# A change to a kernel

A Trainium2 kernel in raw Bass. Each change is traced through the code before it is run; then its result is given, and at the end why.

## The inputs

The reference program's inputs, by name, type and shape:

~~~text
x: float32 [2, 2048, 512]
ctx_768: float32 [2, 77, 384]
L0_xattn_norm_g: float32 [512]
L0_xattn_norm_b: float32 [512]
L0_xattn_tnorm_g: float32 [384]
L0_xattn_tnorm_b: float32 [384]
L0_xattn_Wq: float32 [512, 512]
L0_xattn_bq: float32 [512]
L0_xattn_Wk: float32 [384, 512]
L0_xattn_bk: float32 [512]
L0_xattn_Wv: float32 [384, 512]
L0_xattn_bv: float32 [512]
L0_ffn_U1: float32 [512, 128]
L0_ffn_V1: float32 [128, 2048]
L0_ffn_b1: float32 [2048]
L0_ffn_U2: float32 [2048, 128]
L0_ffn_V2: float32 [128, 512]
L0_ffn_b2: float32 [512]
~~~

## The kernel

This version passes the check below. Parts that the changes do not touch are left out, as marked.

~~~python
from contextlib import ExitStack
import concourse.bass as bass
from concourse import mybir
ALU = mybir.AluOpType
ACT = mybir.ActivationFunctionType
AX = mybir.AxisListType
F32 = mybir.dt.float32
F32R = mybir.dt.float32r
F16 = mybir.dt.float16
BF16 = mybir.dt.bfloat16
P = 128
EPS = 1e-5
HEADS = 16
MAX_AHEAD = 4
LAG = 3
DMA = 16
def at_least(eng, sem, value):
    if isinstance(value, int) and value <= 0:
        return
    eng.wait_ge(sem, value)
def xattn_ffn(nc, x, ctx, norm_g, norm_b, tnorm_g, tnorm_b, Wq, bq, Wk, bk, Wv, bv,
              U1, V1, b1, U2, V2, b2, out):
    B, T, D = x.shape
    N, L = ctx.shape[1], ctx.shape[2]
    HD = D // HEADS
    RANK, F = V1.shape
    assert D == 512 and RANK == P and HD == 32
    DC, LC, FC = D // P, L // P, F // P
    TB = 512
    TT = TB // P
    BLOCKS = B * T // TB
    PER_B = T // TB
    G = HEADS // 4
    J = 4
    KS = 3 * HD + 2
    VW = HD + 1
    HALF = HEADS // 2
    SCALE = float(HD) ** -0.5
    xf = x.rearrange("b t d -> (b t) d")
    of = out.rearrange("b t d -> (b t) d")
    with ExitStack() as stack:
        def sb(name, shape, dt=F32):
            return stack.enter_context(nc.sbuf_tensor(name, shape, dt))
        def psum(name):
            return stack.enter_context(nc.psum_tensor(name, [P, 512], F32))
        def sem(name):
            return stack.enter_context(nc.semaphore(name))
# ... lines 48 to 52 left out
        bqs = sb("bqs", [P, DC])
        b1s = sb("b1s", [P, FC])
        q_bias = sb("q_bias", [P, DC])
# ... lines 56 to 63 left out
        xt = sb("xt", [P, 2, DC, TB], F32R)
# ... lines 65 to 67 left out
        qs = sb("qs", [P, J, G, TB], F32R)
        pt = xn[0:N]
        pw = sb("pw", [P, 2, HEADS * TB], F16)
# ... lines 71 to 85 left out
        sc = [psum(f"sc{i}") for i in range(2)]
        dv = [psum(f"dv{i}") for i in range(4)]
        key_banks = [dv[0], dv[1], dv[2], sc[0]]
        t1_second_banks = [pair[0], sc[1], pair[1], dv[2]]
# ... lines 90 to 94 left out
        k_dram = nc.dram_tensor("k_dram", (2, P, G, B, N), F32, kind="Internal").ap()
        v_dram = nc.dram_tensor("v_dram", (B, N, HEADS * 3 * VW), BF16, kind="Internal").ap()
        raw = pw[:, :, :].rearrange("p a f -> p (a f)").bitcast(F32)
        offset = [0]
        def stage(rows, cols, parts):
            a = raw[:, offset[0]:offset[0] + rows * cols].rearrange("p (c n) -> p c n", c=rows)
            offset[0] += rows * cols
            return a
        wq_raw = stage(DC, D, P)
        wk_raw = stage(LC, D, P)
# ... lines 105 to 109 left out
        qflat = ql[:, :, :].rearrange("p g t -> p (g t)")
        c_raw = qflat[0:N, 0:B * L].rearrange("p (b l) -> p b l", b=B)
        c_nrm = qflat[0:N, B * L:2 * B * L].rearrange("p (b l) -> p b l", b=B)
        v2_raw = ytmp[:, 1, :]
        other = raw[0:N, DC * D:DC * D + HEADS * 3 * VW // 2]
        v_other = other.bitcast(BF16).rearrange("n (h i w) -> n h i w", h=HEADS, i=3)
        vf = raw[0:N, DC * D + HEADS * 3 * VW // 2:DC * D + HEADS * 3 * VW // 2 + D]
        vecs = 2 * B * L
        ng, nb, tg, tb, bks = (qflat[:, vecs + 4 * i:vecs + 4 * i + n] for i, n in enumerate((DC, DC, LC, LC, DC)))
        kf = ytmp[:, 0, 0:B * N]
        k_hl = qs[:, 0:G, 0:2, 0:B * N]
        bv_all = b2_all[0:N, :]
        x_in = sem("x_in"); x1_in = sem("x1_in"); out_done = sem("out_done")
        ctx_in = sem("ctx_in"); kv_vec_in = sem("kv_vec_in"); vec_in = sem("vec_in"); row_in = sem("row_in")
        wq_in = sem("wq_in"); wk_in = sem("wk_in"); wv_in = sem("wv_in"); v1_in = sem("v1_in"); ffn_in = sem("ffn_in")
        k_saved = sem("k_saved"); v_saved = sem("v_saved"); v_other_saved = sem("v_other_saved")
        ks_in = sem("ks_in"); kbd_in = sem("kbd_in"); vs_in = sem("vs_in")
        q_in = sem("q_in"); ql_in = sem("ql_in"); ql_last_in = sem("ql_last_in"); m_in = sem("m_in")
        consts = sem("consts"); cleared = sem("cleared"); const_step = sem("const_step")
        setup_pe = sem("setup_pe"); setup_dve = sem("setup_dve"); setup_step = sem("setup_step")
# ... lines 130 to 137 left out
        norm1 = sem("norm1")
# ... lines 139 to 143 left out
        m_red = sem("m_red"); m_hi = sem("m_hi"); m_lo = sem("m_lo")
        dve_waited = sem("dve_waited"); pool_waited = sem("pool_waited")
        LN1_STEPS, LN2_STEPS = 9, 6
        PH = HEADS - HEADS // 4
        PROLOGUE_PAIR, PROLOGUE_DV = 3 * 4, TT * G + TT
        FFN_WEIGHTS = 4
        Q_DMAS, QL_DMAS, K_DMAS, KBD_DMAS = 2 * J, J, 3 * J, J
        KEYS_DONE = LC + 1 + G
        class Turn:
            def __init__(self, k, has_next=True, has_x=True):
                self.k, self.has_next, self.has_x = k, has_next, has_x
                if has_next:
                    p0 = PROLOGUE_PAIR + 14 * k
                    self.q = [p0, p0 + 1, p0 + 2, p0 + 7]
                    self.t2, self.pu1 = p0 + 3, p0 + 8
                    self.pu2 = p0 + 10 if has_x else p0 + 9
                    self.t1 = [p0 + 9, p0 + 11, p0 + 12, p0 + 13]
                    self.x_use = p0 - DC
                else:
                    p0 = PROLOGUE_PAIR + 14 * k - 4
                    self.t2, self.pu1, self.pu2 = p0, p0 + 4, p0 + 5
                d0 = PROLOGUE_DV + 32 * k
                self.pv, self.sa, self.mt = d0, d0 + 8, d0 + 24
                self.v2 = d0 + 28 if has_next else d0 + 8
                self.sb, self.v1 = 32 * k, 32 * k + 16
                self.norm2 = TT // 2 * (k + 1)
        first = Turn(0)
        last_x = Turn(BLOCKS - 2, has_x=False)
        last = Turn(BLOCKS - 1, has_next=False, has_x=False)
        def run(eng, body):
            body(first)
            with eng.Fori(1, BLOCKS - 2) as k:
                body(Turn(k))
            body(last_x)
            body(last)
        T1_FIRST, Q_FIRST, T1_SECOND = 0, 4, 8
        block = stack.enter_context(nc.Block())
        @block.sync
        def _(sp):
            def tokens(ap, j):
                return ap[bass.ds(j * TB, TB), :].rearrange("(t p) d -> p t d", p=P)
            def load_keys(batch):
                for row, part in ((0, 0), (HD, 0), (2 * HD, 1)):
                    for j in range(J):
                        sp.dma_start(ks[row:row + HD, j].bitcast(F32),
                                     k_dram[part, HD * j:HD * (j + 1), :, bass.ds(batch, 1), :]
                                     .rearrange("d g b n -> d g (b n)")).then_inc(ks_in, DMA)
            def load_diagonal(batch):
                for j in range(J):
                    sp.dma_start(kbd[HD * j:HD * (j + 1), :, N * j:N * (j + 1)].bitcast(F32),
                                 k_dram[0, HD * j:HD * (j + 1), :, bass.ds(batch, 1), :]
                                 .rearrange("d g b n -> d g (b n)")).then_inc(kbd_in, DMA)
            def stack_low(a, b, done):
                for j in range(J):
                    sp.dma_start(qs[HD:2 * HD, j, a:b].bitcast(F32),
                                 ql[HD * j:HD * (j + 1), a:b].bitcast(F32)).then_inc(done, DMA)
            def stack_high():
                for row in (0, 2 * HD):
                    for j in range(J):
                        sp.dma_start(qs[row:row + HD, j].bitcast(F32),
                                     qh[HD * j:HD * (j + 1)].bitcast(F32)).then_inc(q_in, DMA)
            def stack_max():
                for part in range(2):
                    sp.dma_start(qs[3 * HD + part:3 * HD + part + 1].bitcast(F32)
                                 .rearrange("p j g t -> p (j g) t"),
                                 mrow[HEADS * part:HEADS * (part + 1), :]).then_inc(m_in, DMA)
            sp.dma_start(c_raw, ctx.rearrange("b n l -> n b l")).then_inc(ctx_in, DMA)
            sp.dma_start(xn[:], tokens(xf, 0)).then_inc(x_in, DMA)
            for dst, src in ((tg, tnorm_g), (tb, tnorm_b), (bks, bk)):
                sp.dma_start(dst, src).then_inc(kv_vec_in, DMA)
            for dst, src in ((ng, norm_g), (nb, norm_b), (bqs[:], bq), (b1s[:], b1)):
                sp.dma_start(dst, src).then_inc(vec_in, DMA)
            sp.dma_start(wq_raw, Wq.rearrange("(c p) n -> p c n", p=P)).then_inc(wq_in, DMA)
            sp.dma_start(wk_raw, Wk.rearrange("(c p) n -> p c n", p=P)).then_inc(wk_in, DMA)
            sp.dma_start(wv_raw, Wv.rearrange("(c p) n -> p c n", p=P)).then_inc(wv_in, DMA)
            sp.dma_start(bv_all, bv.rearrange("(a d) -> a d", a=1).to_broadcast([N, D])).then_inc(row_in, DMA)
            sp.dma_start(u1_raw, U1.rearrange("(c p) n -> p c n", p=P)).then_inc(ffn_in, DMA)
            sp.dma_start(v2_raw, V2).then_inc(ffn_in, DMA)
            sp.dma_start(u2_raw, U2.rearrange("(c p) n -> p c n", p=P)).then_inc(ffn_in, DMA)
            sp.dma_start(v1_raw, V1).then_inc(v1_in, DMA)
            sp.wait_ge(pair_full, T1_FIRST + DC)
            sp.dma_start(xn[:], tokens(xf, 1)).then_inc(x_in, DMA)
            sp.wait_ge(setup_dve, KEYS_DONE)
            sp.wait_ge(cleared, 2)
            for j in range(J):
                sp.dma_start(kbd[HD * j:HD * (j + 1), :, N * j:N * (j + 1)].bitcast(F32),
                             k_hl[HD * j:HD * (j + 1), :, 0, 0:N].bitcast(F32)).then_inc(kbd_in, DMA)
            for row, part in ((0, 0), (HD, 0), (2 * HD, 1)):
                for j in range(J):
                    sp.dma_start(ks[row:row + HD, j].bitcast(F32),
                                 k_hl[HD * j:HD * (j + 1), :, part, 0:N].bitcast(F32)).then_inc(ks_in, DMA)
            for part in range(2):
                sp.dma_start(k_dram[part].rearrange("p g b n -> p g (b n)"),
                             k_hl[:, :, part, :].bitcast(F32)).then_inc(k_saved, DMA)
            sp.wait_ge(pair_lo, Q_FIRST + G)
            sp.wait_ge(kbd_in, DMA * KBD_DMAS)
            sp.wait_ge(ks_in, DMA * K_DMAS)
            sp.wait_ge(k_saved, DMA * 2)
            stack_low(0, G, ql_in)
            stack_high()
            sp.wait_ge(setup_dve, KEYS_DONE + 1)
            sp.dma_start(v_dram[1], v_other.rearrange("n h i w -> n (h i w)")).then_inc(v_other_saved, DMA)
            sp.wait_ge(dv_free, PROLOGUE_DV)
            stack_max()
            sp.wait_ge(setup_dve, KEYS_DONE + B)
            sp.dma_start(v_dram[0], vs[:].rearrange("n h i w -> n (h i w)")).then_inc(v_saved, DMA)
            sp.dma_start(b2_all[:], b2.rearrange("(a d) -> a d", a=1).to_broadcast([P, D])).then_inc(row_in, DMA)
            def body(t):
                k = t.k
                if t is not first:
                    sp.wait_ge(out_done, DMA * k)
                else:
                    sp.wait_ge(v_saved, DMA)
                    sp.wait_ge(v_other_saved, DMA)
                    sp.wait_ge(w_lo, FFN_WEIGHTS)
                sp.dma_start(x1[:], tokens(xf, k)).then_inc(x1_in, DMA)
                if t.has_next:
                    sp.wait_ge(dv_full, t.pv)
                    load_diagonal((k + 1) // PER_B)
                    sp.wait_ge(sc_full, t.sb + HEADS)
                    load_keys((k + 1) // PER_B)
                    sp.wait_ge(dv_full, t.pv + 2 * TT)
                    sp.dma_start(vs[:].rearrange("n h i w -> n (h i w)"),
                                 v_dram[bass.ds((k + 1) // PER_B, 1)].rearrange("b n f -> (b n) f")
                                 ).then_inc(vs_in, DMA)
                    sp.wait_ge(pair_lo, t.q[1] + 1)
                    stack_low(0, G // 2, ql_in)
                if t.has_x:
                    sp.wait_ge(pair_full, t.t2 + DC)
                    sp.dma_start(xn[:], tokens(xf, k + 2)).then_inc(x_in, DMA)
                if t.has_next:
                    sp.wait_ge(pair_lo, t.q[G - 1] + 1)
                    stack_low(G // 2, G, ql_last_in)
                    stack_high()
                    sp.wait_ge(dv_free, t.mt + TT)
                    stack_max()
                sp.wait_ge(dv_free, t.v2 + TT)
                sp.dma_start(tokens(of, k), x1[:]).then_inc(out_done, DMA)
# ... lines 282 to 284 left out
        def _(pe):
            def three(o, w, m, first_pass, last_pass, low_done=None, low_count=0):
                pe.matmul(o, w(0), m(0), start=first_pass, stop=False)
                pe.matmul(o, w(1), m(0), start=False, stop=False)
                if low_done is not None:
                    pe.wait_ge(low_done, low_count)
                return pe.matmul(o, w(0), m(1), start=False, stop=last_pass)
            def pair_bank(use, u):
                at_least(pe, pair_lo, use - 1)
                return pair[u % 2]
            def dv_bank(use, u):
                at_least(pe, dv_free, use - 3)
                return dv[u % 4]
            def turn_x(bank, c, tiles=range(TT)):
                for tt in tiles:
                    mm = pe.transpose(bank[:, P * tt:P * (tt + 1)], xn[:, tt, P * c:P * (c + 1)], ident[:])
                return mm
            def project_q(use, g, c, bank, x_use):
                if g == 0:
                    pe.wait_ge(pair_hi, x_use + c + 1)
                mm = three(bank[:], lambda i: wq[:, i, c, P * g:P * (g + 1)],
                           lambda i: xt[:, i, c, :], c == 0, c == DC - 1,
                           pair_lo if g == 0 else None, x_use + c + 1)
                if c == DC - 1:
                    mm.then_inc(pair_full, 1)
            def max_pass(use, s):
                g, tt = divmod(s, TT)
                bank = dv_bank(use + s, s)
                pe.matmul(bank[:, 0:J * N], qh[:, g, P * tt:P * (tt + 1)], kbd[:, g, :],
                          start=True, stop=True).then_inc(dv_full, 1)
            def turn_max(use, blk):
                pe.wait_ge(m_lo, blk + 1)
                at_least(pe, dv_free, use - 3)
                for tt in range(TT):
                    mm = pe.transpose(dv[0][0:2 * HEADS, P * tt:P * (tt + 1)], msp[:, tt, :], ident[:])
                mm.then_inc(dv_full, TT)
            def scores(t, h):
                g, j = divmod(h, J)
                if t.has_next and h < 3:
                    chunk = (None, 0, 1)[h] if t is first else (1, 0, 2)[h]
                    if chunk is not None:
                        pe.wait_ge(pair_lo, t.x_use + chunk + 1)
                at_least(pe, sc_done, t.sb + h - 2)
                bank = score_banks[h % 3]
                if h == 0:
                    pe.wait_ge(q_in, DMA * Q_DMAS * (t.k + 1))
                    pe.wait_ge(ql_in, DMA * QL_DMAS * (t.k + 1))
                    at_least(pe, ql_last_in, DMA * QL_DMAS * t.k)
                    pe.wait_ge(m_in, DMA * 2 * (t.k + 1))
                    pe.wait_ge(ks_in, DMA * K_DMAS * (t.k + 1))
                pe.matmul(bank[0:N, :], ks[:, j, g, :], qs[0:KS, j, g, :],
                          start=True, stop=True).then_inc(sc_full, 1)
            def weights_values(t, half, tt, h):
                o = dv[tt][:, VW * (h - HALF * half):VW * (h - HALF * half + 1)]
                w = [pw[0:N, i, TB * h + P * tt:TB * h + P * (tt + 1)] for i in range(2)]
                terms = [(0, 0), (0, 1), (0, 2), (1, 0), (1, 1)]
                for n, (i, v) in enumerate(terms):
                    mm = pe.matmul(o, w[i], vs[:, h, v, :], start=(n == 0), stop=(n == len(terms) - 1))
                return mm
            def weights_ready(t, h):
                pe.wait_ge(pl_odd if h % 2 else pl_even, HALF * t.k + h // 2 + 1)
            def output_rows(t, tt):
                if t.has_next and tt == TT - 1:
                    pe.wait_ge(dv_free, t.mt + TT)
                bank = dv[(tt + 1) % TT]
                rows = slice(P * tt, P * (tt + 1))
                pe.matmul(bank[:], mid[:, 0, rows], v2[:, 0, :], start=True, stop=False)
                pe.matmul(bank[:], mid[:, 0, rows], v2[:, 1, :], start=False, stop=False)
                if tt == 0:
                    pe.wait_ge(pair_lo, t.pu2 + 1)
                pe.matmul(bank[:], mid[:, 1, rows], v2[:, 0, :], start=False, stop=True).then_inc(dv_full, 1)
            pe.wait_ge(consts, 1)
            pe.wait_ge(setup_step, 1)
            for c in range(LC):
                for b in range(B):
                    mm = pe.transpose(dv[c][:, N * b:N * (b + 1)], c_nrm[:, b, P * c:P * (c + 1)], ident[0:N, 0:N])
                mm.then_inc(setup_pe, 1)
            pe.wait_ge(wq_in, DMA)
            pe.wait_ge(vec_in, DMA * 4)
            for g in range(G):
                for c in range(DC):
                    mm = pe.matmul(dv[3][:, g:g + 1], wq_raw[:, c, P * g:P * (g + 1)], nb[:, c:c + 1],
                                   start=(c == 0), stop=(c == DC - 1))
            mm.then_inc(setup_pe, 1)
            pe.wait_ge(wk_in, DMA)
            pe.wait_ge(setup_dve, LC)
            for g in range(G):
                for c in range(LC):
                    mm = pe.matmul(key_banks[g][:, 0:B * N], wk_raw[:, c, P * g:P * (g + 1)], c_t[:, c, :],
                                   start=(c == 0), stop=(c == LC - 1))
                mm.then_inc(setup_pe, 1)
            def values(b, bank):
                for c in range(LC):
                    mm = pe.matmul(bank[0:N, :], c_t[:, c, N * b:N * (b + 1)], wv_raw[:, c, :],
                                   start=(c == 0), stop=(c == LC - 1))
                mm.then_inc(setup_pe, 1)
            pe.wait_ge(norm1, TT)
            for c in range(DC):
                turn_x(pair_bank(T1_FIRST + c, c), c).then_inc(pair_full, 1)
            for g in range(G):
                if g == 0:
                    pe.wait_ge(wq_lo, 1)
                if g == 1:
                    pe.wait_ge(wv_in, DMA)
                    values(1, sc[1])
                for c in range(DC):
                    if c == 0:
                        pair_bank(Q_FIRST + g, g)
                    project_q(Q_FIRST + g, g, c, pair[g % 2], T1_FIRST)
            pe.wait_ge(pair_hi, Q_FIRST + G)
            pe.wait_ge(kbd_in, DMA * KBD_DMAS)
            pe.wait_ge(setup_dve, KEYS_DONE + 1)
            for s in range(TT * G):
                max_pass(0, s)
                if s in (8, 10, 12):
                    if s == 8:
                        pe.wait_ge(norm1, TT * 2)
                        pe.wait_ge(pair_lo, Q_FIRST + G)
                    c = (s - 8) // 2
                    turn_x(t1_second_banks[c], c).then_inc(pair_full, 1)
            turn_max(TT * G, 0)
            values(0, dv[1])
            turn_x(t1_second_banks[3], 3).then_inc(pair_full, 1)
            pe.wait_ge(w_lo, 2)
            def body(t):
                k = t.k
                for h in range(HEADS):
                    if t is first and h == HALF:
                        pe.wait_ge(v_other_saved, DMA)
                        pe.wait_ge(w_lo, 3)
                        pe.wait_ge(setup_dve, KEYS_DONE + B)
                    scores(t, h)
                    if h < HALF:
                        if t.has_next and h in (2, 4, 6, 7):
                            if h == 2:
                                pe.wait_ge(pair_lo, t.x_use + DC)
                            project_q(t.q[0], 0, (2, 4, 6, 7).index(h), q_banks[0], t.x_use)
                    else:
# ... lines 423 to 427 left out
                        for tt in range(TT):
                            mm = weights_values(t, 0, tt, h - HALF)
                            if h == HEADS - 1:
                                mm.then_inc(dv_full, 1)
                if t.has_next:
                    pe.wait_ge(sc_done, t.sb + HEADS - 2)
                    for c in range(DC):
                        project_q(t.q[1], 1, c, q_banks[1], t.x_use)
# ... lines 436 to 517 left out
        def _(act):
            def high(use, bank, o, bias=None):
                act.wait_ge(pair_full, use + 1)
                if bias is None:
                    act.activation(o, bank[:], ACT.Copy).then_inc(pair_hi, 1)
                else:
                    act.activation(o, bank[:], ACT.Identity, bias=bias).then_inc(pair_hi, 1)
            def load_table(func, n):
                at_least(act, tables_in, n)
                act.activation(tables[:], mhalf[:, 0:1], func).then_inc(tables_in, 1)
            def normalise(tt):
                act.activation(xn[:, tt, :], xn[:, tt, :], ACT.Identity, bias=ln1[:, 5, tt:tt + 1],
                               scale=ln1[:, 4, tt:tt + 1]).then_inc(norm1, 1)
            act.wait_ge(wq_in, DMA)
            act.wait_ge(vec_in, DMA * 4)
            for c in range(DC):
                act.activation(wq[:, 0, c, :], wq_raw[:, c, :], ACT.Identity, scale=ng[:, c:c + 1]).then_inc(wq_hi, 1)
            act.wait_ge(ln1_step, LN1_STEPS)
            for tt in range(TT // 2, TT):
                normalise(tt)
            for c in range(DC):
                high(T1_FIRST + c, pair[c % 2], xt[:, 0, c, :])
            act.wait_ge(setup_dve, LC + 1)
            for g in range(G):
                high(Q_FIRST + g, pair[g % 2], qh[:, g, :], q_bias[:, g:g + 1])
                if g == 0:
                    act.wait_ge(ffn_in, DMA * 3)
                    act.copy(u1[:, 0], u1_raw).then_inc(w_hi, 1)
                    act.copy(v2[:, 0], v2_raw).then_inc(w_hi, 1)
# ... lines 547 to 556 left out
            def body(t):
                k = t.k
                for h in range(HEADS):
                    act.wait_ge(sc_full, t.sb + h + 1)
                    at_least(act, pl_odd if h % 2 else pl_even, HALF * k + (h - 4) // 2 + 1)
                    ins = act.activation(pt[:, h % 4, :], score_banks[h % 3][0:N, :], ACT.Exp)
                    if h % 4 == 0:
                        ins = act.activation(pw[0:N, 0, TB * h:TB * (h + 1)], score_banks[h % 3][0:N, :], ACT.Exp)
                    ins.then_inc(sc_done, 1)
                    if t.has_next and h == 7:
                        act.wait_ge(q_in, DMA * Q_DMAS * (k + 1))
                        high(t.q[0], q_banks[0], qh[:, 0, :], q_bias[:, 0:1])
                load_table(ACT.Gelu_apprx_tanh, 2 * k + 1)
                if t.has_next:
                    high(t.q[1], q_banks[1], qh[:, 1, :], q_bias[:, 1:2])
                act.wait_ge(ln2_step, LN2_STEPS * k + 4)
                for tt in range(2):
                    act.activation(xn[:, tt, :], x1[:, tt, :], ACT.Identity, bias=ln2[:, 3, tt:tt + 1],
                                   scale=ln2[:, 1, tt:tt + 1]).then_inc(norm2_act, 1)
                if t.has_next:
                    high(t.q[2], q_banks[2], qh[:, 2, :], q_bias[:, 2:3])
                for c in range(DC):
                    high(t.t2 + c, t2_banks[c], x1t[:, 0, c, :])
                if t.has_next:
                    high(t.q[3], q_banks[3], qh[:, 3, :], q_bias[:, 3:4])
                high(t.pu1, pair[0], mid[:, 0, :])
                if t.has_next:
                    act.wait_ge(ql_in, DMA * QL_DMAS * (k + 2))
                for f in range(FC):
                    act.wait_ge(sc_full, t.v1 + f + 1)
                    if t.has_next and f == G // 2:
                        act.wait_ge(ql_last_in, DMA * QL_DMAS * (k + 1))
                    if f >= 4:
                        act.wait_ge(u2_done, (FC - 1) * k + f - 3)
                    ins = act.activation(ql[:, f % 4, :], hidden_banks[f % 3][:], ACT.Gelu_apprx_tanh,
                                         bias=b1s[:, f:f + 1])
                    if f % 2 == 0:
                        ins = act.activation(x1t[:, 0, f % 4, :], hidden_banks[f % 3][:], ACT.Gelu_apprx_tanh,
                                             bias=b1s[:, f:f + 1])
                    ins.then_inc(sc_done, 1)
                    if t.has_x and f in (FC - 4, FC - 3):
                        if f == FC - 4:
                            act.wait_ge(ln1_step, LN1_STEPS * (k + 3))
                        normalise(f - (FC - 4))
                if t.has_x:
                    high(t.t1[0], t1_banks[0], xt[:, 0, 0, :])
                high(t.pu2, pair[1], mid[:, 0, :])
                if t.has_next:
                    load_table(ACT.Exp, 2 * k + 2)
                if t.has_x:
                    for c in range(1, DC):
                        high(t.t1[c], t1_banks[c], xt[:, 0, c, :])
            run(act, body)
        @block.vector
        def _(dve):
            def low(use, bank, o, hi, bias=None):
                dve.wait_ge(pair_hi, use + 1)
                if bias is None:
                    dve.tensor_tensor(o, bank[:], hi.bitcast(F32), ALU.subtract).then_inc(pair_lo, 1)
                else:
                    dve.scalar_tensor_tensor(out=o, in0=bank[:], scalar=bias, in1=hi.bitcast(F32),
                                             op0=ALU.add, op1=ALU.subtract).then_inc(pair_lo, 1)
            def stats(src, st, mv, part, done, n):
                for tt in range(TT):
                    ins = dve.bn_stats(st[:, tt, :], src[:, tt, :])
                ins.then_inc(part, 1)
                dve.wait_ge(part, n + 1)
                dve.nop().then_inc(dve_waited, 1)
                for tt in range(TT):
                    ins = dve.bn_aggr(mv[:, tt, :], st[:, tt, :])
                ins.then_inc(done, 1)
            def reduce_max(use, s):
                g, tt = divmod(s, TT)
                dve.wait_ge(dv_full, use + s + 1)
                o = mneg[:, tt, :].rearrange("p (j g) -> p j g", j=J)[:, :, g]
                dve.tensor_reduce(o, dv[s % 4][:, 0:J * N].rearrange("p (j n) -> p j n", j=J), AX.X, ALU.max,
                                  negate=True).then_inc(dv_free, 1)
            def split_max(blk, use):
                dve.wait_ge(dv_free, use)
                hi, lo = msp[:, :, 0:HEADS], msp[:, :, HEADS:2 * HEADS]
                dve.tensor_copy(hi.bitcast(F32R), mneg).then_inc(m_hi, 1)
                dve.wait_ge(m_hi, blk + 1)
                dve.tensor_tensor(lo.bitcast(F32R), mneg, hi, ALU.subtract).then_inc(m_lo, 1)
            def save_max(blk, use):
                at_least(dve, m_in, DMA * 2 * blk)
                dve.wait_ge(dv_full, use + TT)
                dve.tensor_copy(mrow, dv[0][0:2 * HEADS, :]).then_inc(dv_free, TT)
# ... lines 644 to 648 left out
            for b in range(B):
                ins = dve.bn_aggr(mv2[0:N, b, :], st2[0:N, b, 0, :])
            ins.then_inc(ctx_stats, 1)
            dve.wait_ge(ctx_coef, 2)
            for b in range(B):
                ins = dve.tensor_scalar(c_nrm[:, b, :], c_raw[:, b, :], mv2[0:N, b, 0:1], ln2[0:N, 1, b:b + 1],
                                        ALU.subtract, ALU.mult)
            ins.then_inc(setup_step, 1)
            dve.wait_ge(x_in, DMA)
            stats(xn, st1, mv1, st1_part, st1_done, 0)
            dve.wait_ge(kv_vec_in, DMA * 3)
            for c in range(LC):
                dve.wait_ge(setup_pe, c + 1)
                dve.tensor_scalar(c_t[:, c, :], dv[c][:, 0:B * N], tg[:, c:c + 1], tb[:, c:c + 1],
                                  ALU.mult, ALU.add).then_inc(setup_dve, 1)
            for c in range(DC):
                dve.wait_ge(wq_hi, c + 1)
                ins = dve.scalar_tensor_tensor(out=wq[:, 1, c, :], in0=wq_raw[:, c, :], scalar=ng[:, c:c + 1],
                                               in1=wq[:, 0, c, :].bitcast(F32), op0=ALU.mult, op1=ALU.subtract)
            ins.then_inc(wq_lo, 1)
            dve.wait_ge(setup_pe, LC + 1)
            dve.tensor_tensor(q_bias[:], dv[3][:, 0:DC], bqs[:], ALU.add).then_inc(setup_dve, 1)
            for c in range(DC):
                low(T1_FIRST + c, pair[c % 2], xt[:, 1, c, :], xt[:, 0, c, :])
            for g in range(G):
                dve.wait_ge(setup_pe, LC + 1 + g + 1)
                dve.wait_ge(setup_dve, LC + 1 + g)
                dve.tensor_scalar(kf, key_banks[g][:, 0:B * N], bks[:, g:g + 1], SCALE,
                                  ALU.add, ALU.mult).then_inc(m_red, 1)
                dve.wait_ge(m_red, 2 * g + 1)
                dve.tensor_copy(k_hl[:, g, 0, :], kf).then_inc(m_red, 1)
                dve.wait_ge(m_red, 2 * g + 2)
                dve.tensor_tensor(k_hl[:, g, 1, :], kf, k_hl[:, g, 0, :].bitcast(F32), ALU.subtract).then_inc(setup_dve, 1)
            def values(b):
                n = B - 1 - b
                step = 2 * G + 6 * n
                if n == 0:
                    dve.wait_ge(row_in, DMA)
                    dve.wait_ge(cleared, 3)
                dve.wait_ge(setup_pe, LC + 1 + G + n + 1)
                dve.tensor_tensor(vf, (dv[1] if b == 0 else sc[1])[0:N, :], bv_all, ALU.add).then_inc(m_red, 1)
                rest = vf.rearrange("n (h d) -> n h d", h=HEADS)
                for i in range(3):
                    part = (vs if b == 0 else v_other)[:, :, i, 0:HD]
                    dve.wait_ge(m_red, step + 2 * i + 1)
                    dve.tensor_copy(part, rest).then_inc(m_red, 1)
                    dve.wait_ge(m_red, step + 2 * i + 2)
                    if i < 2:
                        dve.tensor_tensor(rest, rest, part, ALU.subtract).then_inc(m_red, 1)
                dve.nop().then_inc(setup_dve, 1)
            for g in range(G):
                low(Q_FIRST + g, pair[g % 2], ql[:, g, :].bitcast(F32R), qh[:, g, :], q_bias[:, g:g + 1])
                if g == 0:
                    values(1)
                if g == 1:
                    dve.wait_ge(x_in, DMA * 2)
                    stats(xn, st1, mv1, st1_part, st1_done, 1)
            dve.wait_ge(w_lo, 2)
            for s in range(TT * G):
                reduce_max(0, s)
            split_max(0, TT * G)
            save_max(0, TT * G)
            for c in range(DC):
                low(T1_SECOND + c, t1_second_banks[c], xt[:, 1, c, :], xt[:, 0, c, :])
                if c == 2:
                    values(0)
            def output_rows(blk, use, tt):
                if tt == 0:
                    dve.wait_ge(x1_b2, TT * (blk + 1))
                dve.wait_ge(dv_full, use + tt + 1)
                dve.tensor_tensor(x1[:, tt, :], dv[(tt + 1) % TT][:], x1[:, tt, :], ALU.add).then_inc(dv_free, 1)
            def divide(t, half, tt):
                bank = dv[tt][:, 0:HALF * VW].rearrange("p (h w) -> p h w", w=VW)
                u = TT * half + tt
                dve.wait_ge(dv_full, t.pv + u + 1)
                dve.reciprocal(rinv[:, tt % 2, :], bank[:, :, HD]).then_inc(rinv_done, 1)
                dve.wait_ge(rinv_done, 2 * TT * t.k + u + 1)
                dve.tensor_tensor(y_half[tt].rearrange("p (h d) -> p h d", d=HD), bank[:, :, 0:HD],
                                  rinv[:, tt % 2, :].unsqueeze(2).to_broadcast([P, HALF, HD]),
                                  ALU.mult).then_inc(dv_free, 1)
# ... lines 729 to 820 left out
        def _(pool):
            def coefficients1(n, part=None):
                mean, var = mv1[:, :, 0], mv1[:, :, 1]
                s = LN1_STEPS * n
                if part in (None, 0):
                    coefficients1_first(var, s)
                if part in (None, 1):
                    coefficients1_second(var, s)
                if part in (None, 2):
                    coefficients1_third(mean, s)
            def coefficients1_first(var, s):
                pool.nop().then_inc(pool_waited, 1)
                pool.tensor_scalar(ln1[:, 0, :], var, EPS, 1.0, ALU.add, ALU.mult).then_inc(ln1_step, 1)
                pool.wait_ge(ln1_step, s + 1)
                pool.tensor_tensor(ln1[:, 1, :], ln1[:, 0, :], mhalf[:, 0:TT], ALU.pow).then_inc(ln1_step, 1)
            def coefficients1_second(var, s):
                pool.wait_ge(ln1_step, s + 2)
                pool.tensor_tensor(ln1[:, 2, :], var, ln1[:, 1, :], ALU.mult).then_inc(ln1_step, 1)
                pool.wait_ge(ln1_step, s + 3)
                pool.tensor_tensor(ln1[:, 3, :], ln1[:, 2, :], ln1[:, 1, :], ALU.mult).then_inc(ln1_step, 1)
                pool.wait_ge(ln1_step, s + 4)
                pool.nop().then_inc(pool_waited, 1)
                pool.tensor_scalar(ln1[:, 0, :], ln1[:, 3, :], EPS, 1.0, ALU.add, ALU.mult).then_inc(ln1_step, 1)
                pool.wait_ge(ln1_step, s + 5)
                pool.tensor_tensor(ln1[:, 2, :], ln1[:, 0, :], mhalf[:, 0:TT], ALU.pow).then_inc(ln1_step, 1)
            def coefficients1_third(mean, s):
                pool.wait_ge(ln1_step, s + 6)
                pool.tensor_tensor(ln1[:, 4, :], ln1[:, 1, :], ln1[:, 2, :], ALU.mult).then_inc(ln1_step, 1)
                pool.wait_ge(ln1_step, s + 7)
                pool.tensor_tensor(ln1[:, 3, :], mean, ln1[:, 4, :], ALU.mult).then_inc(ln1_step, 1)
                pool.wait_ge(ln1_step, s + 8)
                pool.nop().then_inc(pool_waited, 1)
                pool.tensor_scalar(ln1[:, 5, :], ln1[:, 3, :], -1.0, 0.0, ALU.mult, ALU.add).then_inc(ln1_step, 1)
                pool.wait_ge(ln1_step, s + 9)
            def normalise(tt):
                pool.nop().then_inc(pool_waited, 1)
                pool.tensor_scalar(xn[:, tt, :], xn[:, tt, :], ln1[:, 4, tt:tt + 1], ln1[:, 5, tt:tt + 1],
                                   ALU.mult, ALU.add).then_inc(norm1, 1)
            def residual(t, half, tt):
                pool.wait_ge(dv_free, t.pv + TT * half + tt + 1)
                part = x1[:, tt, D // 2 * half:D // 2 * (half + 1)]
                pool.tensor_tensor(part, part, y_half[tt], ALU.add).then_inc(x1_sum if half else x1_half, 1)
            def coefficients2(t, half):
# ... lines 864 to 870 left out
                if half == 0:
# ... lines 872 to 875 left out
                    pool.tensor_scalar(ln2[:, 3, a:b], ln2[:, 2, a:b], -1.0, 0.0, ALU.mult,
                                       ALU.add).then_inc(ln2_step, 1)
            pool.memset(mhalf[:], -0.5)
            pool.memset(ident[:], 0.0).then_inc(const_step, 1)
            pool.wait_ge(const_step, 1)
            pool.affine_select(out=ident[:], in_=ident[:], compare_op=ALU.not_equal, fill=1.0, base=0,
                               pattern=[[-1, P]], channel_multiplier=1).then_inc(consts, 1)
            pool.memset(kbd[:].bitcast(F32), 0.0).then_inc(cleared, 1)
            pool.wait_ge(cleared, 1)
            pool.memset(ks[3 * HD:KS].bitcast(F32), 1.0).then_inc(cleared, 1)
            pool.wait_ge(ctx_stats, 2)
            pool.tensor_scalar(ln2[0:N, 0, 0:B], mv2[0:N, 0:B, 1], EPS, 1.0, ALU.add, ALU.mult).then_inc(ctx_coef, 1)
            pool.wait_ge(ctx_coef, 1)
            pool.tensor_tensor(ln2[0:N, 1, 0:B], ln2[0:N, 0, 0:B], mhalf[0:N, 0:B], ALU.pow).then_inc(ctx_coef, 1)
            pool.wait_ge(st1_done, 1)
            coefficients1(0)
            for tt in range(TT // 2):
                normalise(tt)
            pool.wait_ge(cleared, 2)
            pool.memset(vs[:, :, 0, HD:VW], 1.0)
            pool.wait_ge(setup_pe, LC + 1 + G)
            pool.memset(v_other[:, :, 0, HD:VW], 1.0)
            pool.memset(v_other[:, :, 1:3, HD:VW], 0.0)
            pool.memset(vs[:, :, 1:3, HD:VW], 0.0).then_inc(cleared, 1)
            for n, (w, w_raw) in enumerate(((u1, u1_raw), (v2, v2_raw), (u2, u2_raw), (v1, v1_raw))):
                if n == 2:
                    pool.wait_ge(st1_done, 2)
                    coefficients1(1)
                    for tt in range(TT // 2):
                        normalise(tt)
                pool.wait_ge(w_hi, n + 1)
                pool.tensor_tensor(w[:, 1], w_raw, w[:, 0].bitcast(F32), ALU.subtract).then_inc(w_lo, 1)
            def body(t):
                k = t.k
                for h in range(0, HEADS, 2):
                    if h % 4:
                        pool.wait_ge(ph_done, PH * k + 3 * (h // 4) + h % 4)
                    else:
                        pool.wait_ge(sc_done, t.sb + h + 1)
                    hi, lo = (pw[0:N, i, TB * h:TB * (h + 1)] for i in range(2))
                    pool.tensor_tensor(lo, pt[:, h % 4, :], hi, ALU.subtract).then_inc(pl_even, 1)
                pool.wait_ge(x1_in, DMA * (k + 1))
                for tt in range(TT):
                    residual(t, 0, tt)
                for tt in range(TT):
                    residual(t, 1, tt)
                    if tt == TT // 2:
                        coefficients2(t, 0)
                coefficients2(t, 1)
                for n in range(FC // 2):
                    f = 2 * n
                    pool.wait_ge(sc_done, t.v1 + f + 1)
                    pool.tensor_tensor(x1t[:, 1, f % 4, :], ql[:, f % 4, :], x1t[:, 0, f % 4, :].bitcast(F32),
                                       ALU.subtract).then_inc(h_even, 1)
                    if 3 <= n < 6 and t.has_x:
                        if n == 3:
                            pool.wait_ge(st1_done, k + 3)
                        coefficients1(k + 2, n - 3)
                    if n in (0, 1, 2, 5):
                        tt = min(n, TT - 1)
                        if n == 0:
                            pool.wait_ge(norm2_act, t.norm2)
                            pool.wait_ge(norm2_dve, t.norm2)
                            if t is first:
                                pool.wait_ge(row_in, DMA * 2)
                        pool.tensor_tensor(x1[:, tt, :], x1[:, tt, :], b2_all[:], ALU.add).then_inc(x1_b2, 1)
            run(pool, body)
_INS = ['x', 'ctx_768', 'L0_xattn_norm_g', 'L0_xattn_norm_b', 'L0_xattn_tnorm_g', 'L0_xattn_tnorm_b',
        'L0_xattn_Wq', 'L0_xattn_bq', 'L0_xattn_Wk', 'L0_xattn_bk', 'L0_xattn_Wv', 'L0_xattn_bv',
        'L0_ffn_U1', 'L0_ffn_V1', 'L0_ffn_b1', 'L0_ffn_U2', 'L0_ffn_V2', 'L0_ffn_b2']
_CHUNKED = {'L0_xattn_norm_g', 'L0_xattn_norm_b', 'L0_xattn_tnorm_g', 'L0_xattn_tnorm_b', 'L0_xattn_bq',
            'L0_xattn_bk', 'L0_ffn_b1'}
def kernel(**inputs):
# ... lines 949 to 954 left out
    for name in _INS:
# ... lines 956 to 960 left out
        args.append(nc.dram_tensor(f"in_{name}", a.shape, _mybir.dt.from_np(a.dtype), kind="ExternalInput").ap())
    shape = _np.asarray(inputs['x']).shape
    args.append(nc.dram_tensor("out_0", shape, _mybir.dt.float32, kind="ExternalOutput").ap())
# ... lines 964 to 967 left out
~~~

## The check

Each version is built for the chip and then run in the instruction-level simulator with its race detector on. The run must end, and the outputs must be finite and agree with the reference within bounds. A version can fail by a data race, a semaphore race, a deadlock, NaN or inf, wrong values, a read of memory that it has not written, or a refusal by the build. The simulator fills memory that was never written with NaN and refuses most reads of bytes that still belong to an earlier tile.

## Change 1, to the kernel above

~~~diff
--- before.py
+++ after.py
@@ -113,11 +113,12 @@
         v2_raw = ytmp[:, 1, :]
         other = raw[0:N, DC * D:DC * D + HEADS * 3 * VW // 2]
         v_other = other.bitcast(BF16).rearrange("n (h i w) -> n h i w", h=HEADS, i=3)
-        vf = raw[0:N, DC * D + HEADS * 3 * VW // 2:DC * D + HEADS * 3 * VW // 2 + D]
+        vf_at = [(DC + LC) * D, DC * D + HEADS * 3 * VW // 2]
+        vf = [raw[0:N, a:a + D] for a in vf_at]
         vecs = 2 * B * L
         ng, nb, tg, tb, bks = (qflat[:, vecs + 4 * i:vecs + 4 * i + n] for i, n in enumerate((DC, DC, LC, LC, DC)))
         kf = ytmp[:, 0, 0:B * N]
-        k_hl = qs[:, 0:G, 0:2, 0:B * N]
+        k_hl = raw[:, DC * D:DC * D + 2 * G * B * N].bitcast(F32R).rearrange("p (g i n) -> p g i n", g=G, i=2)
         bv_all = b2_all[0:N, :]
         x_in = sem("x_in"); x1_in = sem("x1_in"); out_done = sem("out_done")
         ctx_in = sem("ctx_in"); kv_vec_in = sem("kv_vec_in"); vec_in = sem("vec_in"); row_in = sem("row_in")
@@ -148,7 +149,8 @@
         PROLOGUE_PAIR, PROLOGUE_DV = 3 * 4, TT * G + TT
         FFN_WEIGHTS = 4
         Q_DMAS, QL_DMAS, K_DMAS, KBD_DMAS = 2 * J, J, 3 * J, J
-        KEYS_DONE = LC + 1 + G
+        KEYS_DONE = LC + G
+        BIAS_DONE = LC + G + 1
         class Turn:
             def __init__(self, k, has_next=True, has_x=True):
                 self.k, self.has_next, self.has_x = k, has_next, has_x
@@ -213,8 +215,8 @@
                 sp.dma_start(dst, src).then_inc(kv_vec_in, DMA)
             for dst, src in ((ng, norm_g), (nb, norm_b), (bqs[:], bq), (b1s[:], b1)):
                 sp.dma_start(dst, src).then_inc(vec_in, DMA)
+            sp.dma_start(wk_raw, Wk.rearrange("(c p) n -> p c n", p=P)).then_inc(wk_in, DMA)
             sp.dma_start(wq_raw, Wq.rearrange("(c p) n -> p c n", p=P)).then_inc(wq_in, DMA)
-            sp.dma_start(wk_raw, Wk.rearrange("(c p) n -> p c n", p=P)).then_inc(wk_in, DMA)
             sp.dma_start(wv_raw, Wv.rearrange("(c p) n -> p c n", p=P)).then_inc(wv_in, DMA)
             sp.dma_start(bv_all, bv.rearrange("(a d) -> a d", a=1).to_broadcast([N, D])).then_inc(row_in, DMA)
             sp.dma_start(u1_raw, U1.rearrange("(c p) n -> p c n", p=P)).then_inc(ffn_in, DMA)
@@ -236,23 +238,21 @@
                 sp.dma_start(k_dram[part].rearrange("p g b n -> p g (b n)"),
                              k_hl[:, :, part, :].bitcast(F32)).then_inc(k_saved, DMA)
             sp.wait_ge(pair_lo, Q_FIRST + G)
-            sp.wait_ge(kbd_in, DMA * KBD_DMAS)
-            sp.wait_ge(ks_in, DMA * K_DMAS)
-            sp.wait_ge(k_saved, DMA * 2)
             stack_low(0, G, ql_in)
             stack_high()
-            sp.wait_ge(setup_dve, KEYS_DONE + 1)
-            sp.dma_start(v_dram[1], v_other.rearrange("n h i w -> n (h i w)")).then_inc(v_other_saved, DMA)
             sp.wait_ge(dv_free, PROLOGUE_DV)
             stack_max()
-            sp.wait_ge(setup_dve, KEYS_DONE + B)
+            sp.wait_ge(setup_dve, BIAS_DONE + 1)
             sp.dma_start(v_dram[0], vs[:].rearrange("n h i w -> n (h i w)")).then_inc(v_saved, DMA)
+            sp.wait_ge(setup_dve, BIAS_DONE + B)
+            sp.dma_start(v_dram[1], v_other.rearrange("n h i w -> n (h i w)")).then_inc(v_other_saved, DMA)
             sp.dma_start(b2_all[:], b2.rearrange("(a d) -> a d", a=1).to_broadcast([P, D])).then_inc(row_in, DMA)
             def body(t):
                 k = t.k
                 if t is not first:
                     sp.wait_ge(out_done, DMA * k)
                 else:
+                    sp.wait_ge(k_saved, DMA * 2)
                     sp.wait_ge(v_saved, DMA)
                     sp.wait_ge(v_other_saved, DMA)
                     sp.wait_ge(w_lo, FFN_WEIGHTS)
@@ -324,6 +324,8 @@
                     chunk = (None, 0, 1)[h] if t is first else (1, 0, 2)[h]
                     if chunk is not None:
                         pe.wait_ge(pair_lo, t.x_use + chunk + 1)
+                    else:
+                        pe.wait_ge(m_red, 2 * G + 2)
                 at_least(pe, sc_done, t.sb + h - 2)
                 bank = score_banks[h % 3]
                 if h == 0:
@@ -359,13 +361,6 @@
                 for b in range(B):
                     mm = pe.transpose(dv[c][:, N * b:N * (b + 1)], c_nrm[:, b, P * c:P * (c + 1)], ident[0:N, 0:N])
                 mm.then_inc(setup_pe, 1)
-            pe.wait_ge(wq_in, DMA)
-            pe.wait_ge(vec_in, DMA * 4)
-            for g in range(G):
-                for c in range(DC):
-                    mm = pe.matmul(dv[3][:, g:g + 1], wq_raw[:, c, P * g:P * (g + 1)], nb[:, c:c + 1],
-                                   start=(c == 0), stop=(c == DC - 1))
-            mm.then_inc(setup_pe, 1)
             pe.wait_ge(wk_in, DMA)
             pe.wait_ge(setup_dve, LC)
             for g in range(G):
@@ -381,29 +376,34 @@
             pe.wait_ge(norm1, TT)
             for c in range(DC):
                 turn_x(pair_bank(T1_FIRST + c, c), c).then_inc(pair_full, 1)
+            pe.wait_ge(wq_lo, 1)
             for g in range(G):
-                if g == 0:
-                    pe.wait_ge(wq_lo, 1)
-                if g == 1:
-                    pe.wait_ge(wv_in, DMA)
-                    values(1, sc[1])
                 for c in range(DC):
                     if c == 0:
                         pair_bank(Q_FIRST + g, g)
                     project_q(Q_FIRST + g, g, c, pair[g % 2], T1_FIRST)
+                if g == 0:
+                    pe.wait_ge(vec_in, DMA * 4)
+                    for a in range(G):
+                        for c in range(DC):
+                            mm = pe.matmul(dv[3][:, a:a + 1], wq_raw[:, c, P * a:P * (a + 1)], nb[:, c:c + 1],
+                                           start=(c == 0), stop=(c == DC - 1))
+                    mm.then_inc(setup_pe, 1)
             pe.wait_ge(pair_hi, Q_FIRST + G)
             pe.wait_ge(kbd_in, DMA * KBD_DMAS)
-            pe.wait_ge(setup_dve, KEYS_DONE + 1)
+            pe.wait_ge(setup_dve, BIAS_DONE)
+            pe.wait_ge(wv_in, DMA)
             for s in range(TT * G):
                 max_pass(0, s)
-                if s in (8, 10, 12):
-                    if s == 8:
-                        pe.wait_ge(norm1, TT * 2)
-                        pe.wait_ge(pair_lo, Q_FIRST + G)
-                    c = (s - 8) // 2
+                if s == TT * G // 2:
+                    pe.wait_ge(norm1, TT * 2)
+                    pe.wait_ge(pair_lo, Q_FIRST + G)
+                if s >= TT * G // 2 and s % 2 == 0 and s < TT * G - 2:
+                    c = (s - TT * G // 2) // 2
                     turn_x(t1_second_banks[c], c).then_inc(pair_full, 1)
             turn_max(TT * G, 0)
             values(0, dv[1])
+            values(1, sc[0])
             turn_x(t1_second_banks[3], 3).then_inc(pair_full, 1)
             pe.wait_ge(w_lo, 2)
             def body(t):
@@ -412,7 +412,7 @@
                     if t is first and h == HALF:
                         pe.wait_ge(v_other_saved, DMA)
                         pe.wait_ge(w_lo, 3)
-                        pe.wait_ge(setup_dve, KEYS_DONE + B)
+                        pe.wait_ge(setup_dve, BIAS_DONE + B)
                     scores(t, h)
                     if h < HALF:
                         if t.has_next and h in (2, 4, 6, 7):
@@ -537,7 +537,7 @@
                 normalise(tt)
             for c in range(DC):
                 high(T1_FIRST + c, pair[c % 2], xt[:, 0, c, :])
-            act.wait_ge(setup_dve, LC + 1)
+            act.wait_ge(setup_dve, BIAS_DONE)
             for g in range(G):
                 high(Q_FIRST + g, pair[g % 2], qh[:, g, :], q_bias[:, g:g + 1])
                 if g == 0:
@@ -666,41 +666,35 @@
                 ins = dve.scalar_tensor_tensor(out=wq[:, 1, c, :], in0=wq_raw[:, c, :], scalar=ng[:, c:c + 1],
                                                in1=wq[:, 0, c, :].bitcast(F32), op0=ALU.mult, op1=ALU.subtract)
             ins.then_inc(wq_lo, 1)
-            dve.wait_ge(setup_pe, LC + 1)
-            dve.tensor_tensor(q_bias[:], dv[3][:, 0:DC], bqs[:], ALU.add).then_inc(setup_dve, 1)
             for c in range(DC):
                 low(T1_FIRST + c, pair[c % 2], xt[:, 1, c, :], xt[:, 0, c, :])
             for g in range(G):
-                dve.wait_ge(setup_pe, LC + 1 + g + 1)
-                dve.wait_ge(setup_dve, LC + 1 + g)
+                dve.wait_ge(setup_pe, LC + G)
+                dve.wait_ge(setup_dve, LC + g)
                 dve.tensor_scalar(kf, key_banks[g][:, 0:B * N], bks[:, g:g + 1], SCALE,
                                   ALU.add, ALU.mult).then_inc(m_red, 1)
                 dve.wait_ge(m_red, 2 * g + 1)
                 dve.tensor_copy(k_hl[:, g, 0, :], kf).then_inc(m_red, 1)
                 dve.wait_ge(m_red, 2 * g + 2)
                 dve.tensor_tensor(k_hl[:, g, 1, :], kf, k_hl[:, g, 0, :].bitcast(F32), ALU.subtract).then_inc(setup_dve, 1)
+            dve.wait_ge(setup_pe, BIAS_DONE)
+            dve.tensor_tensor(q_bias[:], dv[3][:, 0:DC], bqs[:], ALU.add).then_inc(setup_dve, 1)
             def values(b):
-                n = B - 1 - b
-                step = 2 * G + 6 * n
-                if n == 0:
-                    dve.wait_ge(row_in, DMA)
-                    dve.wait_ge(cleared, 3)
-                dve.wait_ge(setup_pe, LC + 1 + G + n + 1)
-                dve.tensor_tensor(vf, (dv[1] if b == 0 else sc[1])[0:N, :], bv_all, ALU.add).then_inc(m_red, 1)
-                rest = vf.rearrange("n (h d) -> n h d", h=HEADS)
+                step = 2 * G + 2 + 4 * b
+                rest = vf[b].rearrange("n (h d) -> n h d", h=HEADS)
                 for i in range(3):
                     part = (vs if b == 0 else v_other)[:, :, i, 0:HD]
-                    dve.wait_ge(m_red, step + 2 * i + 1)
-                    dve.tensor_copy(part, rest).then_inc(m_red, 1)
-                    dve.wait_ge(m_red, step + 2 * i + 2)
+                    dve.wait_ge(m_red, step + 2 * i)
+                    ins = dve.tensor_copy(part, rest)
                     if i < 2:
+                        ins.then_inc(m_red, 1)
+                        dve.wait_ge(m_red, step + 2 * i + 1)
                         dve.tensor_tensor(rest, rest, part, ALU.subtract).then_inc(m_red, 1)
-                dve.nop().then_inc(setup_dve, 1)
+                    else:
+                        ins.then_inc(setup_dve, 1)
             for g in range(G):
                 low(Q_FIRST + g, pair[g % 2], ql[:, g, :].bitcast(F32R), qh[:, g, :], q_bias[:, g:g + 1])
                 if g == 0:
-                    values(1)
-                if g == 1:
                     dve.wait_ge(x_in, DMA * 2)
                     stats(xn, st1, mv1, st1_part, st1_done, 1)
             dve.wait_ge(w_lo, 2)
@@ -708,10 +702,19 @@
                 reduce_max(0, s)
             split_max(0, TT * G)
             save_max(0, TT * G)
-            for c in range(DC):
+            for c in range(3):
                 low(T1_SECOND + c, t1_second_banks[c], xt[:, 1, c, :], xt[:, 0, c, :])
-                if c == 2:
-                    values(0)
+            dve.wait_ge(row_in, DMA)
+            dve.wait_ge(cleared, 4)
+            dve.wait_ge(k_saved, DMA * 2)
+            dve.wait_ge(kbd_in, DMA * KBD_DMAS)
+            dve.wait_ge(ks_in, DMA * K_DMAS)
+            for b, bank in enumerate((dv[1], sc[0])):
+                dve.wait_ge(setup_pe, BIAS_DONE + b + 1)
+                dve.tensor_tensor(vf[b], bank[0:N, :], bv_all, ALU.add).then_inc(m_red, 1)
+            low(T1_SECOND + 3, t1_second_banks[3], xt[:, 1, 3, :], xt[:, 0, 3, :])
+            values(0)
+            values(1)
             def output_rows(blk, use, tt):
                 if tt == 0:
                     dve.wait_ge(x1_b2, TT * (blk + 1))
@@ -893,9 +896,6 @@
                 normalise(tt)
             pool.wait_ge(cleared, 2)
             pool.memset(vs[:, :, 0, HD:VW], 1.0)
-            pool.wait_ge(setup_pe, LC + 1 + G)
-            pool.memset(v_other[:, :, 0, HD:VW], 1.0)
-            pool.memset(v_other[:, :, 1:3, HD:VW], 0.0)
             pool.memset(vs[:, :, 1:3, HD:VW], 0.0).then_inc(cleared, 1)
             for n, (w, w_raw) in enumerate(((u1, u1_raw), (v2, v2_raw), (u2, u2_raw), (v1, v1_raw))):
                 if n == 2:
@@ -903,6 +903,11 @@
                     coefficients1(1)
                     for tt in range(TT // 2):
                         normalise(tt)
+                    pool.wait_ge(k_saved, DMA * 2)
+                    pool.wait_ge(kbd_in, DMA * KBD_DMAS)
+                    pool.wait_ge(ks_in, DMA * K_DMAS)
+                    pool.memset(v_other[:, :, 0, HD:VW], 1.0)
+                    pool.memset(v_other[:, :, 1:3, HD:VW], 0.0).then_inc(cleared, 1)
                 pool.wait_ge(w_hi, n + 1)
                 pool.tensor_tensor(w[:, 1], w_raw, w[:, 0].bitcast(F32), ALU.subtract).then_inc(w_lo, 1)
             def body(t):
~~~

### Trace

1. The hunks in order.
 - `vf` becomes two areas in `raw`. `k_hl` moves from `qs` to `raw` at `DC*D`.
 - `KEYS_DONE` = LC+G and `BIAS_DONE` = LC+G+1.
 - SP loads Wk before Wq.
 - SP drops its waits on `kbd_in`, `ks_in` and `k_saved` before stacking, and saves `vs` before `v_other`.
 - `scores` gains a wait on `m_red` for h = 0 of the first turn.
 - On PE the bias matmul (`dv[3]`) moves after Q group 0. Both `values` move to the end, into `dv[1]` and `sc[0]`.
 - ACT waits for `BIAS_DONE`.
 - DVE does the keys, then the bias, then both value splits at the end, with new `m_red` counts.
 - Pool memsets `v_other` later, and `cleared` reaches 4.

2. `setup_pe` counts. Transposes give LC, keys give LC+G, the bias gives LC+G+1 = `BIAS_DONE`, and `values(0)` and `values(1)` give +1 and +2. DVE waits for LC+G, `BIAS_DONE` and `BIAS_DONE + b + 1`, which match. `setup_dve`: `c_t` gives LC, keys LC+G, the bias `BIAS_DONE`, and the value splits +1 and +2. SP, ACT and PE wait for exactly these.

3. `m_red` counts. The keys add 2G and the two adds into `vf` reach 2G+2. In `values(b)`, `step = 2 * G + 2 + 4 * b`. For b = 0 the waits are 2G+2, +1, +2, +3, +4, with four increments. For b = 1 the first wait is 2G+6, already reached. All increments are DVE's, and `scores` waits for 2G+2, when `sc[0]` has been read. No mismatch.

4. Does `k_hl` overwrite live weights? It starts at 2048 floats, the start of `wk_raw`. Its writers wait with `dve.wait_ge(setup_pe, LC + G)`, so every key matmul has finished before g = 0. The old per-group wait would not have sufficed; the new one does.

5. Removed SP waits. Before, `stack_high` overwrote `k_hl` in `qs`, so the key DMAs had to land first. `k_hl` no longer lies there. The next writers over it are Pool's memsets of `v_other` and DVE's `vf[1]` and splits. Pool waits `k_saved`, `kbd_in` and `ks_in` in full, and DVE waits the same three. The later `load_keys` and `load_diagonal` cannot meet these waits early: first-turn SP passes `w_lo` 4 and both value saves beforehand.

6. The bias read is later. `nb` lies in `ql` and `wq_raw` in `raw`. `ql` group writes by `low(Q_FIRST + g)` follow DVE's wait for `BIAS_DONE`, so `nb` outlives its reader. `bqs` is ordered by PE's `vec_in` wait and the increment behind it. Use of `dv[3]` by `max_pass` s = 3 comes after PE's wait on `setup_dve` `BIAS_DONE`, so that read of the bank is over.

7. Can the prologue cycle? Q group 2 needs `pair_lo` 5, hence ACT's high for group 0, hence `BIAS_DONE`. The bias matmul is issued after group 0 and before group 1, so it does not wait on that. Pool's `cleared` 4 needs `st1_done` 2, which DVE produces after Q low 0, and the key DMAs, issued after `KEYS_DONE`. DVE asks for `cleared` 4 only after the maxima. No cycle in the printed lines.

8. PSUM for the values. `values(0)` writes `dv[1]` after `turn_max`, which waited `m_lo`, itself behind all 16 `dv_free`. `sc[0]` held key group 3, read before `BIAS_DONE`. `turn_x` 3 uses `dv[2]`, also drained. DVE's two adds read `dv[1]` after +1 and `sc[0]` after +2. Banks are ordered.

9. Who else uses the bytes of `vf[0]`? `vf_at[0] = (DC + LC) * D`, which is the end of `wk_raw` and so the first element of the third staged block. The stage lines after `wk_raw` are left out. By the load order before the change (Wq, Wk, Wv) the third block would be `wv_raw`, but that line is not printed. If so, `vf[0]` is rows 0:N of `wv_raw[:, 0, :]` exactly.

10. Question: is `wv_raw` dead when `vf[0]` is first written? PE issues `values(0, dv[1])` then `values(1, sc[0])`. Each runs `pe.matmul(bank[0:N, :], c_t[:, c, N * b:N * (b + 1)], wv_raw[:, c, :], ...)` for c from 0, and increments `setup_pe` only on its last matmul. DVE in trip b = 0 waits `setup_pe` ≥ `BIAS_DONE + 1`, met when `values(0)` alone has completed. It then writes `vf[0]`. `values(1)` with c = 0 reads `wv_raw[:, 0, :]`, the same bytes on the same partitions, and has no wait behind DVE's write. DVE's other waits (`row_in`, `cleared` 4, key DMAs) do not order it either: none comes from PE after `values(1)`. The +2 wait stands in trip b = 1, after the write.

11. Does timing save it? The c = 0 matmul follows directly after the increment, so it would probably read first. Still, the Trainium skill's overview page states that the engines are independent and that unsynchronised access to one memory is a hazard; only a semaphore orders them. A detector working from order would report the pair. In the old code `vf` lay inside `wk_raw`, clear of this block, and so `values(0)` could follow `values(1)` there safely.

12. The alternative: if the third block were `u1_raw`, it would span DC*P = 512 floats, the size of `vf[0]`. DVE's `w_lo` ≥ 2 would then have closed it. So the finding hangs on the unprinted stage order.

13. Remaining places. The writes into `pw` for h ≥ 8 overwrite 2048 floats onward in `raw`, holding `v_other` and both `vf`. PE's waits at h == `HALF` on `v_other_saved` and `BIAS_DONE + B` cover them, given the block ends by 4096. `b2_all` is overwritten through SP only after `BIAS_DONE + B`, past both adds of `bv_all`. `vs` is saved after +1. Pool's memsets of `vs` precede `cleared` 3.

14. Weighing. Counts, banks and the cycle check close. One open pair remains: DVE's write of `vf[0]` against PE's read of `wv_raw` chunk 0 in `values(1)`. It arises on every run as an unordered pair if `wv_raw` is the third stage, which the load order makes likely. Values would probably stay right, so the forecast is a data race report, with a pass if the hidden layout differs.

Verdict before the run: it fails with a data race (chance of passing: 32 in 100).

### Result

The version failed with a data race.

~~~text
RaceCondition: Single-core race (core 0)
WRITE(pw) without proper synchronization with prior op READ(pw) which is PE instruction #134, but this WRITE is only synchronized with PE instructions through #133.
Prior Instruction I-518 :  PE Matmult out=[dt.float32@sc0_set:[[512, 77], [1, 512]]] in=[dt.float32@pw_set+3584:[[8192, 128], [1, 512]], dt.float32@pw_set+5197:[[8192, 128], [1, 77]]] start_tensor_calc=True stop_tensor_calc=False tile_size=(128, 128) tile_position=(0, 0) 
Current Instruction I-4253 : DVE TensorTensor wait:S[setup_pe]>=9 out=[dt.float32@pw_set+3584:[[8192, 77], [1, 512]]] in=[dt.float32@dv1_set:[[512, 77], [1, 512]], dt.float32@b2_all_set:[[512, 77], [1, 512]]] op=AluOpType.add  update:S[m_red]++1
~~~

## Trying a fix

Step 10 found this pair: I-4253 is DVE's add into `vf[0]` at `pw_set+3584`, waiting only for `setup_pe` 9, while I-518 (PE #134) is the c = 0 matmul of `values(1, sc[0])`, reading the same bytes. Its closing count is 10, `BIAS_DONE + B`.

~~~diff
--- before.py
+++ after.py
@@ -711,5 +711,5 @@
             dve.wait_ge(ks_in, DMA * K_DMAS)
             for b, bank in enumerate((dv[1], sc[0])):
-                dve.wait_ge(setup_pe, BIAS_DONE + b + 1)
+                dve.wait_ge(setup_pe, BIAS_DONE + B)
                 dve.tensor_tensor(vf[b], bank[0:N, :], bv_all, ALU.add).then_inc(m_red, 1)
             low(T1_SECOND + 3, t1_second_banks[3], xt[:, 1, 3, :], xt[:, 0, 3, :])
~~~

Both adds now start after the last matmul of `values(1)`, so every read of the Wv block precedes the write of `vf[0]`. `setup_pe` reaches 10 without an answer from either add: PE issues `values(1)` directly after `values(0)`, so no cycle appears. `vf[1]` spans 2840 to 3352, inside the finished Wk block, and no count changes. The remaining risk is a second fault in the left-out lines that this race hid. Chance of passing: 82 in 100.

The patched version passed the check.

The run confirms that counting `values(1)` in both trips closes the pair, with no second fault behind it; the patched version was not run on a chip. This cures the fault. It gives up the overlap of the first add, out of `dv[1]`, with the matmuls of `values(1)`. Another place would do: one wait for `BIAS_DONE + B` before the loop, since the b = 1 trip asked for that count already.

## Why change 1 failed

The rule that decides the case is the race detector's: a write must be synchronised with every earlier read of its bytes by another engine, and a count met by the producer of the add's own input does not include a later reader of the destination.

Before the change this pair could not arise, since `vf`, 2840 to 3352, lay inside `wk_raw`, and DVE waited for the key matmuls that read that block.

The overview page of the Trainium skill calls unsynchronised access a real hazard, so a chip is exposed too; no run has shown wrong values there.

The trace in hindsight. The forecast was right. Step 10 decided it, and it holds.

One detail of step 1 is false: on PE only `values(1, sc[1])` moves, to `values(1, sc[0])`, while `values(0, dv[1])` already stood after `turn_max`.

Steps 9 and 12 rested on the left-out stage lines. The message settles them: the read operand is 512 wide at 3584 and feeds `sc[0]`, so the third block is `wv_raw` and the `u1_raw` alternative falls. Step 13's condition holds too, since 3584 + 512 = 4096. Step 3's claim that every `m_red` increment is DVE's covers printed lines only. Step 11's guess that the read would come first was not tested by any run on a chip.

To carry over. When scratch is moved onto a staged weight, list every remaining reader of that weight and check that the writer's waits, directly or through another engine, place it after each reader's last read, not merely after the producer of its own input. Then check which later writer reuses the new place.
